# A change to a kernel

A Trainium2 kernel in raw Bass for eight cores. Each change is traced through the code before it is run; then its result is given, and at the end why.

## The inputs

From the reference program:

~~~python
kernel_name = 'mk_seq_preln_d1_jaxref_2048_3bf881'
def setup_inputs(seed: int = 0):
    np.random.seed(seed)
    _w = jnp.asarray
    def _L0_attn_setup():
        import jax, jax.numpy as jnp
        import numpy as np
        HIDDEN = 2048
        NUM_HEADS = 16
        HEAD_DIM = HIDDEN // NUM_HEADS
        RANK = 64
        BATCH = 1
        SEQ = 2048
        key = jax.random.key(seed)
        k1, k2, k3, k4, k5 = jax.random.split(key, 5)
        s_in = 0.02
        return {'hidden_states': jax.random.normal(k1, (BATCH, SEQ, HIDDEN), jnp.float32), 'Wq': jax.random.normal(k2, (RANK, HIDDEN), jnp.float32) * s_in, 'Wk': jax.random.normal(k3, (RANK, HIDDEN), jnp.float32) * s_in, 'Wv': jax.random.normal(k4, (HIDDEN, HIDDEN), jnp.float32) * s_in, 'Wo': jax.random.normal(k5, (HIDDEN, HIDDEN), jnp.float32) * s_in}
    _L0_attn_in = _L0_attn_setup()
    def _L0_ffn_setup():
        import jax, jax.numpy as jnp
        import numpy as np
        B, S, D, H = (4, 2048, 2048, 8192)
        def fwht(x):
            orig_shape = x.shape
            n = orig_shape[-1]
            x = x.reshape(-1, n)
            h = 1
            while h < n:
                xb = x.reshape(-1, n // (2 * h), 2, h)
                a = xb[:, :, 0, :]
                b = xb[:, :, 1, :]
                x = jnp.stack([a + b, a - b], axis=2).reshape(-1, n)
                h *= 2
            scale = jnp.asarray(1.0 / np.sqrt(n), dtype=x.dtype)
            return (x * scale).reshape(orig_shape)
        key = jax.random.key(seed)
        kx, k1, k2, k3 = jax.random.split(key, 4)
        x = jax.random.normal(kx, (B, S, D), dtype=jnp.float32)
        W1 = jax.random.normal(k1, (H, D), dtype=jnp.float32) * (1.0 / np.sqrt(D))
        W2 = jax.random.normal(k2, (D, H), dtype=jnp.float32) * (1.0 / np.sqrt(H))
        W3 = jax.random.normal(k3, (H, D), dtype=jnp.float32) * (1.0 / np.sqrt(D))
        return {'x': x, 'W1': W1, 'W2': W2, 'W3': W3}
    _L0_ffn_in = _L0_ffn_setup()
    _d = {
        "L0_attn_hidden_states": _L0_attn_in["hidden_states"],
        "L0_attn_Wq": _L0_attn_in["Wq"],
        "L0_attn_Wk": _L0_attn_in["Wk"],
        "L0_attn_Wv": _L0_attn_in["Wv"],
        "L0_attn_Wo": _L0_attn_in["Wo"],
        "L0_ffn_W1": _L0_ffn_in["W1"],
        "L0_ffn_W2": _L0_ffn_in["W2"],
        "L0_ffn_W3": _L0_ffn_in["W3"],
    }
    _x0 = _d["L0_attn_hidden_states"]
    _d["L0_attn_hidden_states"] = jax.random.normal(jax.random.fold_in(jax.random.key(seed), 1), (2, 4096, 2048), dtype=_x0.dtype)
    del _x0
    return _d
~~~

## The kernel

This version passes the check below.

~~~python
import numpy as np
import ml_dtypes
import concourse.bass as bass
import concourse.mybir as mybir
from concourse.bass_utils import run_bass_kernel_spmd
from contextlib import ExitStack
F32 = mybir.dt.float32
BF16 = mybir.dt.bfloat16
U8 = mybir.dt.uint8
AF = mybir.ActivationFunctionType
ALU = mybir.AluOpType
AX = mybir.AxisListType.X
D = 2048
S = 4096
HD = 8192
NJ = S // 128
NG = NJ // 4
OWN = 1024
NI = OWN // 128
NA = HD // 128
EPS = 1e-5
FWHT_SCALE = 1.0 / float(np.sqrt(HD))
KB = 1024
UNITS = [(0, 0), (1, 0), (0, 1), (1, 1)] + [(a, tt) for a in range(2, NA) for tt in range(2)]
UNIT_OF = {at: u for u, at in enumerate(UNITS)}
def build_program():
    nc = bass.Bass("TRN2", target_bir_lowering=False)
    xT = nc.dram_tensor("xT", [NJ, 128, D], F32, kind="ExternalInput").ap()
    wqkH = nc.dram_tensor("wqkH", [128, 16 * 128], F32, kind="ExternalInput").ap()
    wvH = nc.dram_tensor("wvH", [16, 128, 16 * 128], F32, kind="ExternalInput").ap()
    woH = nc.dram_tensor("woH", [4, 128, 4 * D], F32, kind="ExternalInput").ap()
    w1H = nc.dram_tensor("w1H", [NA, 128, 16 * 128], F32, kind="ExternalInput").ap()
    w3H = nc.dram_tensor("w3H", [NA, 128, 16 * 128], F32, kind="ExternalInput").ap()
    w2H = nc.dram_tensor("w2H", [64, 128, 4 * 512], F32, kind="ExternalInput").ap()
    h128_in = nc.dram_tensor("h128", [128, 128], BF16, kind="ExternalInput").ap()
    h64p_in = nc.dram_tensor("h64p", [128, 128], BF16, kind="ExternalInput").ap()
    idt_in = nc.dram_tensor("idt", [128, 128], BF16, kind="ExternalInput").ap()
    out = nc.dram_tensor("out", [OWN, D], F32, kind="ExternalOutput").ap()
    x2_dram = nc.dram_tensor("x2_scratch", [OWN, D], F32, kind="Internal").ap()
    es = ExitStack()
    with es:
        def sb(name, shape, dtype):
            return es.enter_context(nc.sbuf_tensor(name, shape, dtype))
        def sem(name):
            return es.enter_context(nc.semaphore(name))
        def sems(name, n):
            return [sem(f"{name}{i}") for i in range(n)]
        idt = sb("idt_t", [128, 128], BF16)
        h128 = sb("h128_t", [128, 128], BF16)
        h64p = sb("h64p_t", [128, 128], BF16)
        onesf = sb("onesf", [128, 1], F32)
        eps_t = sb("eps_t", [128, 1], F32)
        bn = [sb(f"bn{i}", [128, 4, 6], F32) for i in range(2)]
        mv = sb("mv", [128, NJ, 2], F32)
        lnv = sb("lnv", [128, NJ], F32)
        rstd = sb("rstd", [128, NJ], F32)
        nmr = sb("nmr", [128, NJ], F32)
        mx = sb("mx", [128, 8, NG], F32)
        m_col = sb("m_col", [128, 8], F32)
        m_bf = sb("m_bf", [128, 8], BF16)
        linv = sb("linv", [128, 8], F32)
        pacc = sb("pacc", [128, 512], F32)
        ar = sb("arena", [128, 202 * KB], U8)
        R0, R1, R2, R3 = 0, 128 * KB, 160 * KB, 192 * KB
        def carve(off, dtype, *shape):
            nb = int(np.prod(shape)) * mybir.dt.size(dtype)
            ap = ar[:, off:off + nb].bitcast(dtype)
            if len(shape) == 2:
                ap = ap.rearrange("p (c t) -> p c t", c=shape[0], t=shape[1])
            if len(shape) == 3:
                ap = ap.rearrange("p (b c t) -> p b c t", b=shape[0], c=shape[1], t=shape[2])
            return ap
        y_tok = carve(R0, BF16, 4, NJ, 512)
        wo_sb = carve(R0, BF16, 16, D)
        u_sb = carve(R0 + 64 * KB, BF16, 16, OWN)
        y2n = [carve(R0 + (96 + 4 * i) * KB, BF16, 16, 128) for i in range(2)]
        xb = [carve(R0 + (104 + 8 * i) * KB, F32, 4, 512) for i in range(3)]
        hp = carve(R0, BF16, 64, OWN)
        pt = carve(R1, BF16, NJ, 512)
        wqk = carve(R1, BF16, 16, 128)
        y2 = carve(R1, BF16, 16, OWN)
        yT = [carve(R2 + 16 * KB * i, BF16, 16, 512) for i in range(2)]
        z_sb = carve(R2, BF16, 16, OWN)
        w1_sb = [carve(R2 + 8 * KB * i, BF16, 16, 128) for i in range(4)]
        w3_sb = [carve(R2 + 8 * KB * i + 4 * KB, BF16, 16, 128) for i in range(4)]
        w2_sb = [carve(R2 + 4 * KB * i if i < 8 else R1 + 4 * KB * (i - 8), BF16, 4, 512)
                 for i in range(16)]
        kf = carve(R3, BF16, S)
        qf = carve(R3 + 8 * KB, BF16, OWN)
        wv_sb = [carve(R3, BF16, 16, 128), carve(R3 + 4 * KB, BF16, 16, 128),
                 carve(R0 + 96 * KB, BF16, 16, 128), carve(R0 + 100 * KB, BF16, 16, 128)]
        sg = [carve(R3 + KB * i, BF16, 512) for i in range(4)]
        h1s = [carve(R3 + 4 * KB + 2 * KB * i, BF16, OWN) for i in range(2)]
        x3 = [carve(R3 + 2 * KB * i, F32, 512) for i in range(4)]
        pair = [es.enter_context(nc.psum_tensor(f"pp{i}", [128, 1024], F32)) for i in range(4)]
        bank = [pair[i // 2][:, (i % 2) * 512:(i % 2 + 1) * 512] for i in range(8)]
        bank_t = [b.bitcast(BF16).rearrange("p (c t) -> p c t", c=8, t=128) for b in bank]
        bank_bf = [b.bitcast(BF16) for b in bank]
        s_cst = sem("s_cst")
        s_idt = sem("s_idt")
        s_wqk = sem("s_wqk")
        s_x = sems("s_xld", NJ)
        s_bn = sem("s_bn")
        s_mv = sem("s_mv")
        s_rs = sem("s_rs")
        s_nmr = sem("s_nmr")
        s_nmD = sem("s_nmD")
        s_nmA = sem("s_nmA")
        s_T = sem("s_T")
        s_Te = sem("s_Te")
        s_K = sem("s_K")
        s_kf = sem("s_kf")
        s_S = sem("s_S")
        s_rm = sem("s_rm")
        s_mb = sem("s_mb")
        s_tr = sem("s_tr")
        s_aug = sem("s_aug")
        s_ST = sem("s_ST")
        s_exp = sem("s_exp")
        s_ay = sem("s_ay")
        s_z = sem("s_z")
        s_lred = sem("s_lred")
        s_l = sem("s_l")
        s_linv = sem("s_linv")
        s_wv = sems("s_wv", 4)
        s_v = sem("s_v")
        s_u = sem("s_u")
        s_wo = sems("s_wo", 4)
        s_wom = sem("s_wom")
        s_xb = sems("s_xb", 3)
        s_x2 = sem("s_x2")
        s_bn2 = sem("s_bn2")
        s_mv2 = sem("s_mv2")
        s_rs2 = sem("s_rs2")
        s_y2n = sem("s_y2n")
        s_xst = sems("s_xst", 3)
        s_T2 = sem("s_T2")
        s_y2e = sem("s_y2e")
        s_w1 = sems("s_w1_", 4)
        s_w3 = sems("s_w3_", 4)
        s_g = sem("s_g")
        s_lm = sem("s_lm")
        s_silu = sem("s_silu")
        s_hid = sem("s_hid")
        s_h = sem("s_h")
        s_h1e = sem("s_h1e")
        s_sc = sems("s_sc", 2)
        s_h64 = sem("s_h64")
        s_h2e = sem("s_h2e")
        s_w2 = sems("s_w2_", 16)
        s_w2m = sem("s_w2m")
        s_dn = sem("s_dn")
        s_x2l = sems("s_x2l", 4)
        s_x3 = sem("s_x3")
        s_out = sems("s_out", 4)
        N_CST = 3
        def kf_count(g):
            return g + 1 + min(g + 1, 2)
        def pool_program(e):
            def load_x(jc):
                e.dma_start(out=y_tok[:, :, jc, :],
                            in_=xT[jc, :, :].rearrange("p (b t) -> p b t", b=4, t=512)).then_inc(s_x[jc], 16)
            for jc in range(4):
                load_x(jc)
            e.dma_start(out=wqk.rearrange("p c q -> p (c q)"), in_=wqkH[:, :]).then_inc(s_wqk, 16)
            for jc in range(4, NJ):
                load_x(jc)
            def load_wv(i):
                e.dma_start(out=wv_sb[i % 4].rearrange("p c q -> p (c q)"),
                            in_=wvH[i, :, :]).then_inc(s_wv[i % 4], 16)
            def load_wo(q):
                e.dma_start(out=wo_sb[:, 4 * q:4 * q + 4, :].rearrange("p c o -> p (c o)"),
                            in_=woH[q, :, :]).then_inc(s_wo[q], 16)
            e.wait_ge(s_ST, 32)
            load_wv(0)
            load_wv(1)
            e.wait_ge(s_ay, 20)
            load_wo(0)
            load_wo(1)
            e.wait_ge(s_ay, 24)
            load_wo(2)
            load_wo(3)
            e.wait_ge(s_ay, 32)
            load_wv(2)
            load_wv(3)
            for i in range(4, 16):
                e.wait_ge(s_v, i - 3)
                load_wv(i)
            for a in range(NA):
                if a == 0:
                    e.wait_ge(s_v, 16)
                if a >= 4:
                    e.wait_ge(s_g, UNIT_OF[a - 4, 1] + 1)
                e.dma_start(out=w1_sb[a % 4].rearrange("p c q -> p (c q)"),
                            in_=w1H[a, :, :]).then_inc(s_w1[a % 4], 16)
                if a >= 4:
                    e.wait_ge(s_lm, UNIT_OF[a - 4, 1] + 1)
                e.dma_start(out=w3_sb[a % 4].rearrange("p c q -> p (c q)"),
                            in_=w3H[a, :, :]).then_inc(s_w3[a % 4], 16)
            for q in range(64):
                if q < 8:
                    if q % 2 == 0:
                        e.wait_ge(s_g, UNIT_OF[60 + q // 2, 1] + 1)
                    else:
                        e.wait_ge(s_lm, UNIT_OF[60 + q // 2, 1] + 1)
                elif q < 16:
                    e.wait_ge(s_lm, 128)
                else:
                    ob, bq = divmod(q, 16)
                    e.wait_ge(s_w2m, (2 * ob - 1) * 16 + bq + 1)
                e.dma_start(out=w2_sb[q % 16].rearrange("p c o -> p (c o)"),
                            in_=w2H[q, :, :]).then_inc(s_w2[q % 16], 16)
        def sp_program(e):
            e.dma_start(out=idt[:, :], in_=idt_in[:, :]).then_inc(s_idt, 16)
            e.dma_start(out=h128[:, :], in_=h128_in[:, :]).then_inc(s_idt, 16)
            e.dma_start(out=h64p[:, :], in_=h64p_in[:, :]).then_inc(s_idt, 16)
            def load_xb(ic):
                e.dma_start(out=xb[ic % 3].rearrange("p b t -> p (b t)"),
                            in_=xT[ic, :, :]).then_inc(s_xb[ic % 3], 16)
            e.wait_ge(s_ay, 32)
            for ic in range(3):
                load_xb(ic)
            for ic in range(NI):
                e.wait_ge(s_x2, 4 * ic + 4)
                e.dma_start(out=x2_dram[ic * 128:(ic + 1) * 128, :],
                            in_=xb[ic % 3].rearrange("p b t -> p (b t)")).then_inc(s_xst[ic % 3], 16)
                if ic + 3 < NI:
                    e.wait_ge(s_xst[ic % 3], 16 * (ic // 3 + 1))
                    e.wait_ge(s_y2n, ic + 1)
                    load_xb(ic + 3)
            e.wait_ge(s_xst[0], 48)
            e.wait_ge(s_xst[1], 48)
            e.wait_ge(s_xst[2], 32)
            e.wait_ge(s_wom, 32)
            e.wait_ge(s_y2n, NI)
            e.wait_ge(s_T2, 2 * NI)
            for a in range(NA):
                e.wait_ge(s_h1e, UNIT_OF[a, 1] + 1)
                for s in range(2):
                    e.dma_start(out=hp[s * 64 + a:s * 64 + a + 1, :, :],
                                in_=h1s[a % 2][s * 64:(s + 1) * 64, :]).then_inc(s_sc[a % 2], 16)
            e.wait_ge(s_sc[0], 32 * 32)
            e.wait_ge(s_sc[1], 32 * 32)
            e.wait_ge(s_h, 128)
            for n in range(32):
                p, tc = divmod(n, 4)
                ob, tg = divmod(p, 2)
                tch = tg * 4 + tc
                if n >= 4:
                    e.wait_ge(s_out[n % 4], 16 * (n // 4))
                e.dma_start(out=x3[n % 4],
                            in_=x2_dram[tch * 128:(tch + 1) * 128,
                                        ob * 512:(ob + 1) * 512]).then_inc(s_x2l[n % 4], 16)
            for k in range(4):
                e.wait_ge(s_out[k], 16 * 8)
        def act_program(e):
            def rs(b):
                two = slice(2 * b, 2 * b + 2)
                e.wait_ge(s_mv, 2 * b + 2)
                e.activation(lnv[:, two], mv[:, two, 1], AF.Ln, bias=eps_t[:, :]).then_inc(s_rs, 1)
                e.wait_ge(s_rs, 2 * b + 1)
                e.activation(rstd[:, two], lnv[:, two], AF.Exp, scale=-0.5).then_inc(s_rs, 1)
            def norm_act(jc):
                e.wait_ge(s_nmr, jc // 2 + 1)
                yv = y_tok[:, :, jc, :]
                e.activation(yv, yv, AF.Identity, bias=nmr[:, jc:jc + 1],
                             scale=rstd[:, jc:jc + 1]).then_inc(s_nmA, 1)
            def t_evict(jc):
                g, j4 = divmod(jc, 4)
                if g >= 2 and j4 == 0:
                    e.wait_ge(s_K, g - 1)
                for h in range(2):
                    n = 2 * jc + h
                    e.wait_ge(s_T, n + 1)
                    e.copy(yT[g % 2][:, 8 * h:8 * h + 8, j4 * 128:(j4 + 1) * 128],
                           bank_t[n % 4]).then_inc(s_Te, 1)
            def kf_evict(g):
                e.wait_ge(s_K, g + 1)
                if g < 2:
                    e.copy(qf[0:64, g * 512:(g + 1) * 512], bank[4][0:64, :]).then_inc(s_kf, 1)
                e.copy(kf[0:64, g * 512:(g + 1) * 512], bank[4][64:128, :]).then_inc(s_kf, 1)
            e.wait_ge(s_cst, N_CST)
            for slot in range(2, NJ + 7):
                if slot % 2 == 0 and slot <= NJ:
                    rs((slot - 2) // 2)
                if slot % 2 == 1 and 3 <= slot < NJ:
                    norm_act(slot - 2)
                if 4 <= slot < NJ + 4:
                    t_evict(slot - 4)
                if slot % 4 == 2 and slot >= 10:
                    kf_evict((slot - 10) // 4)
            for hf in range(2):
                if hf == 1:
                    e.wait_ge(s_ay, 16)
                    e.wait_ge(s_lred, 8)
                for jp in range(16):
                    e.wait_ge(s_ST, 16 * hf + jp + 1)
                    e.activation(pt[:, 2 * jp:2 * jp + 2, :], pair[jp % 2][:, :],
                                 AF.Exp).then_inc(s_exp, 1)
                for dc in range(16):
                    e.wait_ge(s_ay, 16 * hf + dc + 1)
                    b = 4 + dc if dc < 4 else dc % 4
                    e.copy(z_sb[:, dc, hf * 512:(hf + 1) * 512], bank[b]).then_inc(s_z, 1)
            for i in range(16):
                e.wait_ge(s_v, i + 1)
                e.copy(u_sb[:, i, :], pair[i % 4][:, :]).then_inc(s_u, 1)
            def rs2(ic):
                e.wait_ge(s_mv2, ic + 1)
                e.activation(lnv[:, ic:ic + 1], mv[:, ic, 1:2], AF.Ln, bias=eps_t[:, :]).then_inc(s_rs2, 1)
                e.wait_ge(s_rs2, 2 * ic + 1)
                e.activation(rstd[:, ic:ic + 1], lnv[:, ic:ic + 1], AF.Exp, scale=-0.5).then_inc(s_rs2, 1)
            def y2_evict(ic):
                for h in range(2):
                    e.wait_ge(s_T2, 2 * ic + h + 1)
                    e.copy(y2[:, 8 * h:8 * h + 8, ic * 128:(ic + 1) * 128],
                           bank_t[6 + h]).then_inc(s_y2e, 1)
            rs2(0)
            for ic in range(1, NI):
                y2_evict(ic - 1)
                rs2(ic)
            def silu(u):
                e.wait_ge(s_g, u + 1)
                if u >= 4:
                    e.wait_ge(s_h, u - 3)
                e.activation(sg[u % 4], bank[u % 2], AF.Silu).then_inc(s_silu, 1)
            def h1_evict(u):
                a, tt = UNITS[u]
                e.wait_ge(s_h, u + 1)
                if a >= 2 and tt == 0:
                    e.wait_ge(s_sc[a % 2], 32 * (a // 2))
                e.copy(h1s[a % 2][:, tt * 512:(tt + 1) * 512], bank[4 + u % 2]).then_inc(s_h1e, 1)
            silu(0)
            y2_evict(NI - 1)
            for u in range(1, 128):
                silu(u)
                h1_evict(u - 1)
            h1_evict(127)
            for b in range(64):
                e.wait_ge(s_h64, b + 1)
                e.activation(hp[:, b, :], pair[2 + b % 2][:, :], AF.Copy,
                             scale=FWHT_SCALE).then_inc(s_h2e, 1)
            for n in range(32):
                p, tc = divmod(n, 4)
                ob, tg = divmod(p, 2)
                tch = tg * 4 + tc
                e.wait_ge(s_x3, n + 1)
                e.dma_start(out=out[tch * 128:(tch + 1) * 128, ob * 512:(ob + 1) * 512],
                            in_=x3[n % 4]).then_inc(s_out[n % 4], 16)
        def dve_program(e):
            e.memset(onesf[:, :], 1.0).then_inc(s_cst, 1)
            e.memset(eps_t[:, :], EPS).then_inc(s_cst, 1)
            e.memset(kf[64:65, :], 1.0).then_inc(s_cst, 1)
            def stats(jc):
                e.wait_ge(s_x[jc], 16)
                for b in range(4):
                    e.bn_stats(bn[jc % 2][:, b, :], y_tok[:, b, jc, :]).then_inc(s_bn, 1)
                e.wait_ge(s_bn, 4 * jc + 4)
                e.bn_aggr(mv[:, jc, :], bn[jc % 2][:, :, :]).then_inc(s_mv, 1)
            def norm(jc):
                e.wait_ge(s_rs, 2 * (jc // 2) + 2)
                yv = y_tok[:, :, jc, :]
                e.tensor_scalar(yv, yv, mv[:, jc, 0:1], rstd[:, jc:jc + 1],
                                ALU.subtract, ALU.mult).then_inc(s_nmD, 1)
            def neg_mean(jc):
                e.wait_ge(s_rs, 2 * (jc // 2) + 2)
                e.scalar_tensor_tensor(nmr[:, jc:jc + 1], mv[:, jc, 0:1], -1.0,
                                       rstd[:, jc:jc + 1], ALU.mult, ALU.mult).then_inc(s_nmr, 1)
            def row_max(n, ic, g, b):
                e.wait_ge(s_S, n + 1)
                e.reduce_max(mx[:, ic, g:g + 1], bank[b], axis=AX).then_inc(s_rm, 1)
            def max_row(hf, b):
                e.wait_ge(s_rm, 32 * hf + 32)
                e.reduce_max(m_col[:, 4 * hf:4 * hf + 4], mx[:, 4 * hf:4 * hf + 4, :],
                             axis=AX).then_inc(s_mb, 1)
                e.wait_ge(s_mb, 2 * hf + 1)
                e.tensor_copy(m_bf[:, 4 * hf:4 * hf + 4], m_col[:, 4 * hf:4 * hf + 4]).then_inc(s_mb, 1)
                e.wait_ge(s_tr, hf + 1)
                e.tensor_scalar_mul(qf[64:65, hf * 512:(hf + 1) * 512], bank_bf[b][0:1, 0:512],
                                    -1.0).then_inc(s_aug, 1)
            def l_reduce(hf, k):
                e.wait_ge(s_exp, 16 * hf + 16)
                if hf == 1:
                    e.wait_ge(s_l, 1)
                e.reduce_sum(pacc[:, 64 * k:64 * k + 64],
                             pt[:, :, 64 * k:64 * k + 64].rearrange("p j i -> p i j"),
                             axis=AX).then_inc(s_lred, 1)
            def l_inverse(hf):
                e.wait_ge(s_l, hf + 1)
                e.reciprocal(linv[:, 4 * hf:4 * hf + 4], bank[4][:, 0:4]).then_inc(s_linv, 1)
            for slot in range(NJ + 11):
                if slot < NJ:
                    stats(slot)
                if slot % 2 == 0 and 2 <= slot < NJ:
                    neg_mean(slot - 1)
                    norm(slot - 2)
                if slot == NJ:
                    norm(NJ - 2)
                    norm(NJ - 1)
                if slot >= 11:
                    g, ic = divmod(slot - 11, 4)
                    n = 4 * g + ic
                    row_max(n, ic, g, 5 + n % 3)
            max_row(0, 4)
            for k in range(8):
                for m in range(4 * k, 4 * k + 4):
                    row_max(32 + m, 4 + m // 8, m % 8, 4 + m % 4)
                l_reduce(0, k)
            max_row(1, 5)
            l_inverse(0)
            for k in range(8):
                l_reduce(1, k)
            l_inverse(1)
            def norm2(ic):
                e.wait_ge(s_rs2, 2 * ic + 2)
                if ic >= 2:
                    e.wait_ge(s_T2, 2 * (ic - 2) + 2)
                e.tensor_scalar(y2n[ic % 2].rearrange("p c t -> p (c t)"),
                                xb[ic % 3].rearrange("p b t -> p (b t)"),
                                mv[:, ic, 0:1], rstd[:, ic:ic + 1],
                                ALU.subtract, ALU.mult).then_inc(s_y2n, 1)
            e.wait_ge(s_v, 16)
            for ic in range(NI):
                e.wait_ge(s_xb[ic % 3], 16 * (ic // 3 + 1))
                for ob in range(4):
                    n = 4 * ic + ob
                    xv = xb[ic % 3][:, ob, :]
                    e.wait_ge(s_wom, n + 1)
                    if n == 0:
                        e.wait_ge(s_linv, 2)
                    e.scalar_tensor_tensor(xv, bank[n % 6], linv[:, ic:ic + 1], xv,
                                           ALU.mult, ALU.add).then_inc(s_x2, 1)
                    if ob == 0 and ic >= 1:
                        norm2(ic - 1)
                    e.wait_ge(s_x2, n + 1)
                    e.bn_stats(bn[ic % 2][:, ob, :], xv).then_inc(s_bn2, 1)
                e.wait_ge(s_bn2, 4 * ic + 4)
                e.bn_aggr(mv[:, ic, :], bn[ic % 2][:, :, :]).then_inc(s_mv2, 1)
            norm2(NI - 1)
            for u in range(128):
                e.wait_ge(s_silu, u + 1)
                e.wait_ge(s_lm, u + 1)
                e.tensor_tensor(sg[u % 4], sg[u % 4], bank[2 + u % 2], ALU.mult).then_inc(s_hid, 1)
            for n in range(32):
                p, tc = divmod(n, 4)
                e.wait_ge(s_dn, n + 1)
                e.wait_ge(s_x2l[n % 4], 16 * (n // 4 + 1))
                e.tensor_tensor(x3[n % 4], x3[n % 4], bank[4 * (p % 2) + tc], ALU.add).then_inc(s_x3, 1)
        def pe_program(e):
            def y_cols(jc, dc):
                return y_tok[:, dc // 4, jc, (dc % 4) * 128:(dc % 4 + 1) * 128]
            def transposes(jc):
                if jc % 2 == 0 or jc == NJ - 1:
                    e.wait_ge(s_nmD, (jc + 1) // 2 + 1)
                else:
                    e.wait_ge(s_nmA, jc // 2 + 1)
                for h in range(2):
                    n = 2 * jc + h
                    if n >= 4:
                        e.wait_ge(s_Te, n - 3)
                    for c in range(8):
                        mm = e.transpose(bank_t[n % 4][:, c, :], y_cols(jc, 8 * h + c), idt[:, :])
                    mm.then_inc(s_T, 1)
            def kq(g):
                if g == 0:
                    e.wait_ge(s_wqk, 16)
                else:
                    e.wait_ge(s_kf, kf_count(g - 1))
                e.wait_ge(s_Te, 8 * g + 8)
                for c in range(16):
                    mm = e.matmul(bank[4], wqk[:, c, :], yT[g % 2][:, c, :],
                                  start=(c == 0), stop=(c == 15))
                mm.then_inc(s_K, 1)
            def score(n, ii, j, b):
                e.matmul(bank[b], qf[0:64, ii * 128:(ii + 1) * 128], kf[0:64, j * 512:(j + 1) * 512],
                         start=True, stop=True).then_inc(s_S, 1)
            def score0(g, ic):
                n = 4 * g + ic
                if ic == 0:
                    e.wait_ge(s_kf, kf_count(g))
                if n >= 3:
                    e.wait_ge(s_rm, n - 2)
                score(n, ic, g, 5 + n % 3)
            def max_transpose(hf, b):
                e.wait_ge(s_mb, 2 * hf + 2)
                for ic in range(4):
                    mm = e.transpose(bank_bf[b][0:1, ic * 128:(ic + 1) * 128],
                                     m_bf[:, 4 * hf + ic:4 * hf + ic + 1], idt[:, :])
                mm.then_inc(s_tr, 1)
            def scores_t(hf, jp):
                if jp >= 2:
                    e.wait_ge(s_exp, 16 * hf + jp - 1)
                for h in range(2):
                    jc = 2 * jp + h
                    mm = e.matmul(bank[2 * (jp % 2) + h], kf[0:65, jc * 128:(jc + 1) * 128],
                                  qf[0:65, hf * 512:(hf + 1) * 512], start=True, stop=True)
                mm.then_inc(s_ST, 1)
            def l_matmul(hf):
                e.wait_ge(s_lred, 8 * hf + 8)
                for ic in range(4):
                    mm = e.matmul(bank[4][:, ic:ic + 1], pacc[:, ic * 128:(ic + 1) * 128], onesf[:, :],
                                  start=True, stop=True)
                mm.then_inc(s_l, 1)
            e.wait_ge(s_idt, 48)
            for jc in range(NJ):
                transposes(jc)
                if jc % 4 == 0 and jc >= 8:
                    score0(jc // 4 - 2, 0)
                    score0(jc // 4 - 2, 1)
                if jc % 4 == 1 and jc >= 8:
                    score0(jc // 4 - 2, 2)
                if jc % 4 == 1 and jc >= 4:
                    kq(jc // 4 - 1)
                if jc % 4 == 2 and jc >= 8:
                    score0(jc // 4 - 2, 3)
            for ic in range(3):
                score0(NG - 2, ic)
            kq(NG - 1)
            score0(NG - 2, 3)
            for ic in range(4):
                score0(NG - 1, ic)
            max_transpose(0, 4)
            for hf in range(2):
                e.wait_ge(s_aug, hf + 1)
                e.wait_ge(s_rm, 32 * hf + 32)
                if hf == 0:
                    e.wait_ge(s_Te, 64)
                else:
                    e.wait_ge(s_z, 14)
                scores_t(hf, 0)
                if hf == 1:
                    e.wait_ge(s_z, 16)
                    e.wait_ge(s_linv, 1)
                scores_t(hf, 1)
                for jp in range(16):
                    e.wait_ge(s_exp, 16 * hf + jp + 1)
                    for jc in (2 * jp, 2 * jp + 1):
                        for dc in range(4):
                            mm = e.matmul(bank[4 + dc], y_cols(jc, dc), pt[:, jc, :],
                                          start=(jc == 0), stop=(jc == NJ - 1))
                            if jc == NJ - 1:
                                mm.then_inc(s_ay, 1)
                    if jp + 2 < 16:
                        scores_t(hf, jp + 2)
                for dc in range(4, 16):
                    if dc >= 8:
                        e.wait_ge(s_z, 16 * hf + dc - 3)
                    for jc in range(NJ):
                        mm = e.matmul(bank[dc % 4], y_cols(jc, dc), pt[:, jc, :],
                                      start=(jc == 0), stop=(jc == NJ - 1))
                    mm.then_inc(s_ay, 1)
                    if hf == 0 and dc < 12:
                        for m in range(4 * (dc - 4), 4 * (dc - 4) + 4):
                            if m < 4:
                                e.wait_ge(s_z, m + 1)
                            else:
                                e.wait_ge(s_rm, 32 + m - 3)
                            score(32 + m, 4 + m // 8, m % 8, 4 + m % 4)
                    if hf == 0 and dc == 13:
                        e.wait_ge(s_rm, 64)
                        max_transpose(1, 5)
                    if dc == 13:
                        e.wait_ge(s_z, 16 * hf + 4)
                        l_matmul(hf)
            for i in range(16):
                e.wait_ge(s_wv[i % 4], 16 * (i // 4 + 1))
                if i == 2:
                    e.wait_ge(s_linv, 2)
                if i >= 4:
                    e.wait_ge(s_u, i - 3)
                for c in range(16):
                    if i == 0:
                        e.wait_ge(s_z, 16 + max(c + 1, 14))
                    if i == 1 and c == 0:
                        e.wait_ge(s_z, 32)
                    for hf in range(2):
                        mm = e.matmul(bank[2 * (i % 4) + hf], wv_sb[i % 4][:, c, :],
                                      z_sb[:, c, hf * 512:(hf + 1) * 512],
                                      start=(c == 0), stop=(c == 15))
                mm.then_inc(s_v, 1)
            def t2(ic):
                e.wait_ge(s_y2n, ic + 1)
                for h in range(2):
                    if ic >= 1:
                        e.wait_ge(s_y2e, 2 * (ic - 1) + h + 1)
                    for c in range(8):
                        mm = e.transpose(bank_t[6 + h][:, c, :], y2n[ic % 2][:, 8 * h + c, :], idt[:, :])
                    mm.then_inc(s_T2, 1)
            for ic in range(NI):
                for ob in range(4):
                    n = 4 * ic + ob
                    if n >= 6:
                        e.wait_ge(s_x2, n - 5)
                    for c in range(16):
                        if n == 0:
                            if c % 4 == 0:
                                e.wait_ge(s_wo[c // 4], 16)
                            e.wait_ge(s_u, max(c + 1, 13))
                        mm = e.matmul(bank[n % 6], u_sb[:, c, ic * 128:(ic + 1) * 128],
                                      wo_sb[:, c, ob * 512:(ob + 1) * 512],
                                      start=(c == 0), stop=(c == 15))
                    mm.then_inc(s_wom, 1)
                    if ob == 2 and ic >= 1:
                        t2(ic - 1)
            def had128(u):
                e.wait_ge(s_hid, u + 1)
                if u >= 2:
                    e.wait_ge(s_h1e, u - 1)
                e.matmul(bank[4 + u % 2], h128[:, :], sg[u % 4], start=True, stop=True).then_inc(s_h, 1)
            for u in range(128):
                a, tt = UNITS[u]
                e.wait_ge(s_w1[a % 4], 16 * (a // 4 + 1))
                e.wait_ge(s_y2e, 8 * tt + 8)
                if u < 2:
                    e.wait_ge(s_x2, 31 + u)
                else:
                    e.wait_ge(s_silu, u - 1)
                for c in range(16):
                    mm = e.matmul(bank[u % 2], w1_sb[a % 4][:, c, :], y2[:, c, tt * 512:(tt + 1) * 512],
                                  start=(c == 0), stop=(c == 15))
                mm.then_inc(s_g, 1)
                if u >= 1:
                    had128(u - 1)
                e.wait_ge(s_w3[a % 4], 16 * (a // 4 + 1))
                if u >= 2:
                    e.wait_ge(s_hid, u - 1)
                for c in range(16):
                    mm = e.matmul(bank[2 + u % 2], w3_sb[a % 4][:, c, :], y2[:, c, tt * 512:(tt + 1) * 512],
                                  start=(c == 0), stop=(c == 15))
                mm.then_inc(s_lm, 1)
                if u == 0:
                    t2(NI - 1)
            had128(127)
            def had64(b):
                if b >= 2:
                    e.wait_ge(s_h2e, b - 1)
                for h in range(2):
                    mm = e.matmul(bank[4 + 2 * (b % 2) + h], h64p[:, :], hp[:, b, h * 512:(h + 1) * 512],
                                  start=True, stop=True)
                mm.then_inc(s_h64, 1)
            e.wait_ge(s_sc[0], 32 * 32)
            e.wait_ge(s_sc[1], 32 * 32)
            e.wait_ge(s_silu, 128)
            e.wait_ge(s_hid, 128)
            e.wait_ge(s_h1e, 128)
            had64(0)
            had64(1)
            for p in range(8):
                ob, tg = divmod(p, 2)
                for b in range(64):
                    q = 16 * ob + b // 4
                    if b % 4 == 0:
                        e.wait_ge(s_w2[q % 16], 16 * (ob + 1))
                    if p == 0:
                        e.wait_ge(s_h2e, b + 1)
                    if p == 1 and b == 0:
                        e.wait_ge(s_h2e, 64)
                    for tc in range(4):
                        if p >= 2 and b == 0:
                            e.wait_ge(s_x3, 4 * (p - 2) + tc + 1)
                        mm = e.matmul(bank[4 * (p % 2) + tc],
                                      hp[:, b, (4 * tg + tc) * 128:(4 * tg + tc + 1) * 128],
                                      w2_sb[q % 16][:, b % 4, :], start=(b == 0), stop=(b == 63))
                        if b == 63:
                            mm.then_inc(s_dn, 1)
                    if b % 4 == 3 and b != 63:
                        mm.then_inc(s_w2m, 1)
                    if p == 0 and b + 2 < 64:
                        had64(b + 2)
        with nc.Block() as block:
            block.gpsimd(pool_program)
            block.sync(sp_program)
            block.scalar(act_program)
            block.vector(dve_program)
            block.tensor(pe_program)
    return nc
def _hadamard(n):
    h = np.array([[1.0]], dtype=np.float32)
    while h.shape[0] < n:
        h = np.block([[h, h], [h, -h]])
    return h
def prep_inputs(L0_attn_hidden_states, L0_attn_Wq, L0_attn_Wk, L0_attn_Wv,
                L0_attn_Wo, L0_ffn_W1, L0_ffn_W2, L0_ffn_W3):
    x = np.asarray(L0_attn_hidden_states)
    wqkT = np.concatenate([np.asarray(L0_attn_Wq), np.asarray(L0_attn_Wk)], axis=0).T
    wvT = np.asarray(L0_attn_Wv).T
    woT = np.asarray(L0_attn_Wo).T
    w1T = np.asarray(L0_ffn_W1).T
    w3T = np.asarray(L0_ffn_W3).T
    w2T = np.asarray(L0_ffn_W2).T
    base = {
        "wqkH": np.ascontiguousarray(
            wqkT.reshape(16, 128, 128).transpose(1, 0, 2).reshape(128, 16 * 128)),
        "wvH": np.ascontiguousarray(
            wvT.reshape(16, 128, 16, 128).transpose(2, 1, 0, 3).reshape(16, 128, 16 * 128)),
        "woH": np.ascontiguousarray(
            woT.reshape(4, 4, 128, D).transpose(0, 2, 1, 3).reshape(4, 128, 4 * D)),
        "w1H": np.ascontiguousarray(
            w1T.reshape(16, 128, NA, 128).transpose(2, 1, 0, 3).reshape(NA, 128, 16 * 128)),
        "w3H": np.ascontiguousarray(
            w3T.reshape(16, 128, NA, 128).transpose(2, 1, 0, 3).reshape(NA, 128, 16 * 128)),
        "w2H": np.ascontiguousarray(
            w2T.reshape(64, 2, 16, 4, 4, 512).transpose(4, 2, 1, 0, 3, 5).reshape(64, 128, 4 * 512)),
        "idt": np.eye(128, dtype=ml_dtypes.bfloat16),
        "h128": _hadamard(128).astype(ml_dtypes.bfloat16),
    }
    h64 = _hadamard(64)
    h64p = np.zeros((128, 128), dtype=np.float32)
    h64p[0:64, 0:64] = h64
    h64p[64:128, 64:128] = h64
    base["h64p"] = h64p.astype(ml_dtypes.bfloat16)
    in_maps = []
    for core in range(8):
        b, r = core // 4, core % 4
        m = dict(base)
        m["xT"] = np.ascontiguousarray(np.roll(x[b], -r * OWN, axis=0).reshape(NJ, 128, D))
        in_maps.append(m)
    return in_maps
def kernel(**inputs):
    in_maps = prep_inputs(**inputs)
    nc = build_program()
    res = run_bass_kernel_spmd(nc, in_maps, core_ids=list(range(8)))
    out = np.empty((2, S, D), dtype=np.float32)
    for core in range(8):
        b, r = core // 4, core % 4
        out[b, r * OWN:(r + 1) * OWN, :] = res.results[core]["out"]
    return out
~~~

## The check

Each version is built for the chip and then run in the instruction-level simulator with its race detector on. The run must end, and the outputs must be finite and agree with the reference within bounds. A version can fail by a data race, a semaphore race, a deadlock, NaN or inf, wrong values, a read of memory that it has not written, or a refusal by the build. The simulator fills memory that was never written with NaN and refuses most reads of bytes that still belong to an earlier tile.

## Change 1, to the kernel above

~~~diff
--- before.py
+++ after.py
@@ -78,6 +78,9 @@
         hp = carve(R0, BF16, 64, OWN)
         pt = carve(R1, BF16, NJ, 512)
         wqk = carve(R1, BF16, 16, 128)
+        wqk_f = carve(R1 + 4 * KB, F32, 16, 128)
+        avg = carve(R1 + 12 * KB, F32, 128)
+        kt = [carve(R1 + 13 * KB + KB * i, BF16, 4, 128) for i in range(2)]
         y2 = carve(R1, BF16, 16, OWN)
         yT = [carve(R2 + 16 * KB * i, BF16, 16, 512) for i in range(2)]
         z_sb = carve(R2, BF16, 16, OWN)
@@ -99,6 +102,8 @@
         s_cst = sem("s_cst")
         s_idt = sem("s_idt")
         s_wqk = sem("s_wqk")
+        s_wm = sem("s_wm")
+        s_wc = sem("s_wc")
         s_x = sems("s_xld", NJ)
         s_bn = sem("s_bn")
         s_mv = sem("s_mv")
@@ -109,6 +114,8 @@
         s_T = sem("s_T")
         s_Te = sem("s_Te")
         s_K = sem("s_K")
+        s_ks = sem("s_ks")
+        s_kT = sem("s_kT")
         s_kf = sem("s_kf")
         s_S = sem("s_S")
         s_rm = sem("s_rm")
@@ -153,17 +160,18 @@
         s_x2l = sems("s_x2l", 4)
         s_x3 = sem("s_x3")
         s_out = sems("s_out", 4)
-        N_CST = 3
+        N_CST = 4
+        def norm_on_act(jc):
+            return jc % 4 == 3 and jc < NJ - 1
+        def norm_rank(jc):
+            return sum(1 for k in range(jc + 1) if norm_on_act(k) == norm_on_act(jc))
         def kf_count(g):
             return g + 1 + min(g + 1, 2)
         def pool_program(e):
             def load_x(jc):
                 e.dma_start(out=y_tok[:, :, jc, :],
                             in_=xT[jc, :, :].rearrange("p (b t) -> p b t", b=4, t=512)).then_inc(s_x[jc], 16)
-            for jc in range(4):
-                load_x(jc)
-            e.dma_start(out=wqk.rearrange("p c q -> p (c q)"), in_=wqkH[:, :]).then_inc(s_wqk, 16)
-            for jc in range(4, NJ):
+            for jc in range(NJ):
                 load_x(jc)
             def load_wv(i):
                 e.dma_start(out=wv_sb[i % 4].rearrange("p c q -> p (c q)"),
@@ -211,6 +219,7 @@
                 e.dma_start(out=w2_sb[q % 16].rearrange("p c o -> p (c o)"),
                             in_=w2H[q, :, :]).then_inc(s_w2[q % 16], 16)
         def sp_program(e):
+            e.dma_start(out=wqk_f.rearrange("p c q -> p (c q)"), in_=wqkH[:, :]).then_inc(s_wqk, 16)
             e.dma_start(out=idt[:, :], in_=idt_in[:, :]).then_inc(s_idt, 16)
             e.dma_start(out=h128[:, :], in_=h128_in[:, :]).then_inc(s_idt, 16)
             e.dma_start(out=h64p[:, :], in_=h64p_in[:, :]).then_inc(s_idt, 16)
@@ -261,34 +270,50 @@
                 e.wait_ge(s_rs, 2 * b + 1)
                 e.activation(rstd[:, two], lnv[:, two], AF.Exp, scale=-0.5).then_inc(s_rs, 1)
             def norm_act(jc):
-                e.wait_ge(s_nmr, jc // 2 + 1)
+                e.wait_ge(s_nmr, jc // 4 + 1)
                 yv = y_tok[:, :, jc, :]
                 e.activation(yv, yv, AF.Identity, bias=nmr[:, jc:jc + 1],
                              scale=rstd[:, jc:jc + 1]).then_inc(s_nmA, 1)
             def t_evict(jc):
                 g, j4 = divmod(jc, 4)
                 if g >= 2 and j4 == 0:
-                    e.wait_ge(s_K, g - 1)
+                    e.wait_ge(s_K, 4 * (g - 1))
                 for h in range(2):
                     n = 2 * jc + h
                     e.wait_ge(s_T, n + 1)
                     e.copy(yT[g % 2][:, 8 * h:8 * h + 8, j4 * 128:(j4 + 1) * 128],
                            bank_t[n % 4]).then_inc(s_Te, 1)
+            def k_scale(jc):
+                g, j4 = divmod(jc, 4)
+                w = 128 if g < 2 else 64
+                e.wait_ge(s_rs, 2 * (jc // 2) + 2)
+                e.wait_ge(s_K, 2 * (jc // 2) + 2)
+                if g >= 2 and j4 == 0:
+                    e.wait_ge(s_kT, g - 1)
+                e.activation(kt[g % 2][:, j4, 0:w], bank[4][:, j4 * 128:j4 * 128 + w], AF.Identity,
+                             scale=rstd[:, jc:jc + 1]).then_inc(s_ks, 1)
             def kf_evict(g):
-                e.wait_ge(s_K, g + 1)
+                e.wait_ge(s_kT, g + 1)
+                cols = slice(g * 512, (g + 1) * 512)
                 if g < 2:
-                    e.copy(qf[0:64, g * 512:(g + 1) * 512], bank[4][0:64, :]).then_inc(s_kf, 1)
-                e.copy(kf[0:64, g * 512:(g + 1) * 512], bank[4][64:128, :]).then_inc(s_kf, 1)
+                    e.copy(qf[0:64, cols], bank_bf[5][0:64, 0:512]).then_inc(s_kf, 1)
+                    e.copy(kf[0:64, cols], bank_bf[5][64:128, 0:512]).then_inc(s_kf, 1)
+                else:
+                    e.copy(kf[0:64, cols], bank_bf[5][0:64, 0:512]).then_inc(s_kf, 1)
             e.wait_ge(s_cst, N_CST)
-            for slot in range(2, NJ + 7):
+            for slot in range(1, NJ + 2):
+                if slot <= NJ:
+                    t_evict(slot - 1)
                 if slot % 2 == 0 and slot <= NJ:
                     rs((slot - 2) // 2)
-                if slot % 2 == 1 and 3 <= slot < NJ:
-                    norm_act(slot - 2)
-                if 4 <= slot < NJ + 4:
-                    t_evict(slot - 4)
-                if slot % 4 == 2 and slot >= 10:
-                    kf_evict((slot - 10) // 4)
+                if slot % 2 == 1 and 3 <= slot <= NJ + 1:
+                    k_scale(slot - 3)
+                    k_scale(slot - 2)
+                if slot % 4 == 3 and slot >= 7:
+                    kf_evict((slot - 7) // 4)
+                if slot % 4 == 2 and 6 <= slot <= NJ:
+                    norm_act(slot - 3)
+            kf_evict(NG - 1)
             for hf in range(2):
                 if hf == 1:
                     e.wait_ge(s_ay, 16)
@@ -349,7 +374,11 @@
         def dve_program(e):
             e.memset(onesf[:, :], 1.0).then_inc(s_cst, 1)
             e.memset(eps_t[:, :], EPS).then_inc(s_cst, 1)
+            e.memset(avg, 1.0 / D).then_inc(s_cst, 1)
             e.memset(kf[64:65, :], 1.0).then_inc(s_cst, 1)
+            e.wait_ge(s_wm, 1)
+            e.tensor_tensor(wqk, wqk_f, bank[7][:, 0:128].unsqueeze(1).broadcast_to([128, 16, 128]),
+                            ALU.subtract).then_inc(s_wc, 1)
             def stats(jc):
                 e.wait_ge(s_x[jc], 16)
                 for b in range(4):
@@ -358,6 +387,7 @@
                 e.bn_aggr(mv[:, jc, :], bn[jc % 2][:, :, :]).then_inc(s_mv, 1)
             def norm(jc):
                 e.wait_ge(s_rs, 2 * (jc // 2) + 2)
+                e.wait_ge(s_T, 2 * jc + 2)
                 yv = y_tok[:, :, jc, :]
                 e.tensor_scalar(yv, yv, mv[:, jc, 0:1], rstd[:, jc:jc + 1],
                                 ALU.subtract, ALU.mult).then_inc(s_nmD, 1)
@@ -387,20 +417,22 @@
             def l_inverse(hf):
                 e.wait_ge(s_l, hf + 1)
                 e.reciprocal(linv[:, 4 * hf:4 * hf + 4], bank[4][:, 0:4]).then_inc(s_linv, 1)
-            for slot in range(NJ + 11):
-                if slot < NJ:
-                    stats(slot)
-                if slot % 2 == 0 and 2 <= slot < NJ:
-                    neg_mean(slot - 1)
-                    norm(slot - 2)
-                if slot == NJ:
-                    norm(NJ - 2)
-                    norm(NJ - 1)
-                if slot >= 11:
-                    g, ic = divmod(slot - 11, 4)
-                    n = 4 * g + ic
-                    row_max(n, ic, g, 5 + n % 3)
+            def row_max0(n):
+                row_max(n, n % 4, n // 4, 6 + n % 2)
+            for slot in range(NJ):
+                stats(slot)
+                if slot % 4 == 1 and slot >= 5:
+                    neg_mean(slot - 2)
+                if slot >= 8:
+                    row_max0(slot - 8)
+            dve_norms = [jc for jc in range(NJ) if not norm_on_act(jc)]
+            norm(dve_norms[0])
+            norm(dve_norms[1])
+            for n in range(NJ - 8, NJ):
+                row_max0(n)
             max_row(0, 4)
+            for jc in dve_norms[2:]:
+                norm(jc)
             for k in range(8):
                 for m in range(4 * k, 4 * k + 4):
                     row_max(32 + m, 4 + m // 8, m % 8, 4 + m % 4)
@@ -449,10 +481,7 @@
             def y_cols(jc, dc):
                 return y_tok[:, dc // 4, jc, (dc % 4) * 128:(dc % 4 + 1) * 128]
             def transposes(jc):
-                if jc % 2 == 0 or jc == NJ - 1:
-                    e.wait_ge(s_nmD, (jc + 1) // 2 + 1)
-                else:
-                    e.wait_ge(s_nmA, jc // 2 + 1)
+                e.wait_ge(s_x[jc], 16)
                 for h in range(2):
                     n = 2 * jc + h
                     if n >= 4:
@@ -460,16 +489,33 @@
                     for c in range(8):
                         mm = e.transpose(bank_t[n % 4][:, c, :], y_cols(jc, 8 * h + c), idt[:, :])
                     mm.then_inc(s_T, 1)
-            def kq(g):
-                if g == 0:
-                    e.wait_ge(s_wqk, 16)
-                else:
-                    e.wait_ge(s_kf, kf_count(g - 1))
-                e.wait_ge(s_Te, 8 * g + 8)
+            def center_mean():
+                e.wait_ge(s_wqk, 16)
+                e.wait_ge(s_cst, N_CST)
                 for c in range(16):
-                    mm = e.matmul(bank[4], wqk[:, c, :], yT[g % 2][:, c, :],
+                    mm = e.matmul(bank[7][:, 0:128], avg, wqk_f[:, c, :], start=(c == 0), stop=(c == 15))
+                mm.then_inc(s_wm, 1)
+            def k_tok(jc):
+                g, j4 = divmod(jc, 4)
+                w = 128 if g < 2 else 64
+                if jc == 0:
+                    e.wait_ge(s_wc, 1)
+                e.wait_ge(s_Te, 2 * jc + 2)
+                if jc >= 2 and jc % 2 == 0:
+                    e.wait_ge(s_ks, jc)
+                for c in range(16):
+                    mm = e.matmul(bank[4][:, j4 * 128:j4 * 128 + w],
+                                  yT[g % 2][:, c, j4 * 128:(j4 + 1) * 128], wqk[:, c, 128 - w:128],
                                   start=(c == 0), stop=(c == 15))
                 mm.then_inc(s_K, 1)
+            def k_transpose(g):
+                w = 128 if g < 2 else 64
+                e.wait_ge(s_ks, 4 * g + 4)
+                if g >= 1:
+                    e.wait_ge(s_kf, kf_count(g - 1))
+                for j4 in range(4):
+                    mm = e.transpose(bank_bf[5][0:w, j4 * 128:(j4 + 1) * 128], kt[g % 2][:, j4, 0:w], idt[:, :])
+                mm.then_inc(s_kT, 1)
             def score(n, ii, j, b):
                 e.matmul(bank[b], qf[0:64, ii * 128:(ii + 1) * 128], kf[0:64, j * 512:(j + 1) * 512],
                          start=True, stop=True).then_inc(s_S, 1)
@@ -477,9 +523,9 @@
                 n = 4 * g + ic
                 if ic == 0:
                     e.wait_ge(s_kf, kf_count(g))
-                if n >= 3:
-                    e.wait_ge(s_rm, n - 2)
-                score(n, ic, g, 5 + n % 3)
+                if n >= 2:
+                    e.wait_ge(s_rm, n - 1)
+                score(n, ic, g, 6 + n % 2)
             def max_transpose(hf, b):
                 e.wait_ge(s_mb, 2 * hf + 2)
                 for ic in range(4):
@@ -501,21 +547,29 @@
                                   start=True, stop=True)
                 mm.then_inc(s_l, 1)
             e.wait_ge(s_idt, 48)
-            for jc in range(NJ):
-                transposes(jc)
-                if jc % 4 == 0 and jc >= 8:
-                    score0(jc // 4 - 2, 0)
-                    score0(jc // 4 - 2, 1)
-                if jc % 4 == 1 and jc >= 8:
-                    score0(jc // 4 - 2, 2)
-                if jc % 4 == 1 and jc >= 4:
-                    kq(jc // 4 - 1)
-                if jc % 4 == 2 and jc >= 8:
-                    score0(jc // 4 - 2, 3)
-            for ic in range(3):
-                score0(NG - 2, ic)
-            kq(NG - 1)
+            center_mean()
+            for slot in range(NJ):
+                transposes(slot)
+                if slot >= 2:
+                    k_tok(slot - 2)
+                if slot % 4 == 2 and slot >= 6:
+                    k_transpose((slot - 6) // 4)
+                if slot >= 8:
+                    g, j4 = divmod(slot - 8, 4)
+                    if j4 == 0:
+                        score0(g, 0)
+                        score0(g, 1)
+                    if j4 == 1:
+                        score0(g, 2)
+                    if j4 == 2:
+                        score0(g, 3)
+            k_tok(NJ - 2)
+            score0(NG - 2, 0)
+            score0(NG - 2, 1)
+            k_tok(NJ - 1)
+            score0(NG - 2, 2)
             score0(NG - 2, 3)
+            k_transpose(NG - 1)
             for ic in range(4):
                 score0(NG - 1, ic)
             max_transpose(0, 4)
@@ -534,6 +588,8 @@
                 for jp in range(16):
                     e.wait_ge(s_exp, 16 * hf + jp + 1)
                     for jc in (2 * jp, 2 * jp + 1):
+                        if hf == 0:
+                            e.wait_ge(s_nmA if norm_on_act(jc) else s_nmD, norm_rank(jc))
                         for dc in range(4):
                             mm = e.matmul(bank[4 + dc], y_cols(jc, dc), pt[:, jc, :],
                                           start=(jc == 0), stop=(jc == NJ - 1))
~~~

### Trace

1. Hunks in order.
- New carves in R1: `wqk_f` (4–12 KiB), `avg` (12–12.5 KiB), `kt[0..1]` (13–15 KiB).
- New semaphores `s_wm`, `s_wc`, `s_ks`, `s_kT`; `N_CST` 4; `norm_on_act`, `norm_rank`.
- Pool: the cast load of `wqk` goes. SP: an F32 load of `wqk_f`.
- ACT: `norm_act` count jc//4+1, `t_evict` waits `4 * (g - 1)`, new `k_scale`, `kf_evict` reads bank 5, new slot order.
- DVE: `avg` memset, centering into `wqk`, `norm` also waits on `s_T`, scores use banks 6/7, most norms come after `max_row(0, 4)`.
- PE: transposes wait on `s_x`; `center_mean`, `k_tok`, `k_transpose`; score banks and waits; attention waits on `s_nmA`/`s_nmD`.

2. Space. `wqk` is 16·128·2 = 4 KiB, `wqk_f` 8 KiB, `avg` 512 B, each `kt` 4·128·2 = 1 KiB: no overlap, inside R1's 32 KiB. `pt` covers them later. Its first exp waits on `s_ST`, behind every `k_tok` and `k_transpose` in PE order, and the DVE reader of `wqk_f` precedes `s_wc`, which `k_tok(0)` waits on. The overlay is ordered.

3. Centering. `avg` is 1/2048, so the 16-step sum gives each column's mean over 2048 rows, in all 128 partitions of bank 7. Then x·(w − mean w) equals (x − mean x)·w; rstd is applied in `k_scale`. Is the DVE read of `wqk_f` ordered after the DMA? It waits on `s_wm`, raised after PE's `e.wait_ge(s_wqk, 16)`. `avg` is under PE's `s_cst` wait of 4, and there are four memsets. The F32 DMA on SP does not cast. The tensor_tensor has one PSUM input and writes SBUF. F32 operands for PE already occur in `l_matmul`. The `unsqueeze(1).broadcast_to` is a zero-step middle dimension; nothing printed speaks against it.

4. Transposes and yT. `transposes(jc)` reads raw y_tok after `s_x[jc]`, and bank n%4 is reused after `s_Te` n−3. For g=2, `t_evict(8)` waits on `s_K` 4, all of group 0; for g=7, 24, all of group 5. Right for a two-deep yT.

5. Bank 4. Can `k_tok` write while ACT reads the bank? `k_scale` waits `2 * (jc // 2) + 2`, so both of a pair are finished; the next even jc waits on `s_ks` ≥ jc, so both have been read. jc=0,1 → `s_K` 2; jc=2 waits `s_ks` 2; jc=30 waits 30. The odd member writes while nobody reads. A `start` clears bits across the whole 2 KiB bank, as the Trainium skill's PSUM page says, but not data, and each group completes before the next begins, so earlier columns survive.

6. kt and bank 5. `kt[g%2]` is rewritten at g≥2 after `s_kT` g−1, the transpose of group g−2. `k_transpose(g)` waits on `s_ks` 4g+4 and on `s_kf` `kf_count(g-1)`: 2, 4, 5, up to 9, matching two increments for g<2 and one after. For g<2, q is in partitions 0–63 and k in 64–127; for g≥2, columns 64–128 of `wqk` are k, landing in 0–63, as `kf_evict` reads. Output stays bf16, with each 128-element run unit-step. Shapes agree.

7. In-place normalisation. May `norm_act(3)` overwrite y_tok before transposes read it? It has no `s_T` wait of its own, but ACT slot 6 first runs `t_evict(5)`, whose `s_T` 12 covers jc=3. Its `s_nmr` 1 comes from `neg_mean(3)` in DVE slot 5, whose `s_rs` 4 implies the stats are finished. ACT norms are jc=3..27, seven; `neg_mean` runs in slots 5..29, also seven. DVE norms wait on `s_T` 2jc+2 and `s_rs`.

8. Attention reads. At hf=0 each jc waits for its rank: jc=0 → `s_nmD` 1, jc=3 → `s_nmA` 1, jc=4 → `s_nmD` 4, jc=31 → `s_nmD` 25. DVE's list 0,1,2,4,… ends with 30,31 and has 25 entries. Later reads and hf=1 follow these waits on the same queue.

9. Deadlock, middle trip g. PE slot 4g+6 `k_transpose(g)` needs `k_scale(4g+3)` in ACT slot 4g+5, which needs `k_tok(4g+3)` in PE slot 4g+5. ACT slot 4g+7 `kf_evict(g)` first needs `k_scale(4g+5)`, hence `k_tok(4g+5)` in PE slot 4g+7; that precedes PE slot 4g+8, where `score0(g, 0)` waits on kf. DVE `row_max0(4g)` is in DVE slot 4g+8, after its stats. ACT `rs` in slot 2b+2 needs DVE slot 2b+1, whose earlier row_max needs PE slots ≤ 2b, which need ACT slots ≤ 2b−1. Every chain points backwards.

10. The tail. `k_tok(30)` needs `s_ks` 30, ACT slot 31. `score0(6,0)` needs `kf_evict(6)`, the same slot, after `k_transpose(6)` in PE slot 30. `score0(6,1)`, n=25, needs `s_rm` 24, DVE slot 31's n=23. `k_tok(31)` needs `s_Te` 64, ACT slot 32, whose `rs(15)` follows. n=26 needs n=24, after two DVE norms that only wait on old counts. ACT slot 33 scales 30 and 31 for `k_transpose(7)`, then `kf_evict(7)`. `max_row(0,4)` gets 32 row maxima; the remaining norms then wait on nothing unfinished, and PE's attention waits for them before it needs second-half row maxima. It drains.

11. Banks at the hand-over. `max_transpose(0, 4)` takes bank 4 after `s_ks` 32; attention takes bank 5 after `kf_count(7)` = 10, banks 6/7 after `s_rm` 32, and bank 4 after `s_aug`. Score banks: n waits on `s_rm` n−1, the reader of n−2 with the same parity. Bank 7 starts after centering, because `k_tok(0)` waited on `s_wc`.

12. Values. Raw bf16 x has about unit scale, and q and k are rounded to bf16, as before, now after fp32 scaling; the bf16 transpose adds no rounding. Error should stay of the same size.

13. Weighing. No race, cycle or unwritten read was found. The riskiest new access is the in-place normalisation under the transposes, closed by `e.wait_ge(s_T, 2 * jc + 2)` on DVE and by the preceding `t_evict` on ACT. What remains is the builder's view of the broadcast operand. The forecast is that the version passes.

Verdict before the run: it passes the check (chance of passing: 85 in 100).

### Result

The version passed the check. It also gave the right result on a Trainium2 chip.

## Why change 1 passed

A near version failed with a data race:

~~~text
PsumBankConflict: PSUM bank conflict (core 0): Activation READ(pp2) and the earlier PE WRITE(pp2) both use PSUM bank 4, partitions 0-31, and nothing orders them: the earlier instruction is PE instruction #112 and engine Activation is only synchronized with PE instructions through #80.
Prior Instruction I-3536 :  PE Matmult out=[dt.float32@pp2_set+128:[[1024, 128], [1, 128]]] in=[dt.bfloat16@arena_set+67456:[[103424, 128], [1, 128]], dt.bfloat16@arena_set+89728:[[103424, 128], [1, 128]]] start_tensor_calc=False stop_tensor_calc=True tile_size=(128, 128) tile_position=(0, 0)  update:S[s_K]++1
[cut]
~~~

From that version to this one:

~~~diff
--- before.py
+++ after.py
@@ -288,5 +288,5 @@
                 w = 128 if g < 2 else 64
                 e.wait_ge(s_rs, 2 * (jc // 2) + 2)
-                e.wait_ge(s_K, jc + 1)
+                e.wait_ge(s_K, 2 * (jc // 2) + 2)
                 if g >= 2 and j4 == 0:
                     e.wait_ge(s_kT, g - 1)
@@ -502,6 +502,6 @@
                     e.wait_ge(s_wc, 1)
                 e.wait_ge(s_Te, 2 * jc + 2)
-                if g >= 1 and j4 == 0:
-                    e.wait_ge(s_ks, 4 * g)
+                if jc >= 2 and jc % 2 == 0:
+                    e.wait_ge(s_ks, jc)
                 for c in range(16):
                     mm = e.matmul(bank[4][:, j4 * 128:j4 * 128 + w],
~~~

The tightest new place is bank 4. The results of four 128-token blocks share it, each `k_tok` writing 128 columns, or 64 from g=2 on, while ACT's `k_scale` reads it. Distinct columns do not separate the two engines: the Trainium skill's PSUM page says that two engines on one bank and quadrant at once collide even at disjoint columns.

In the near version `k_scale(jc)` waited only for `jc + 1` on `s_K`, and `k_tok` waited on `s_ks` only at `j4 == 0`. `k_scale(0)` could therefore read while `k_tok(1)` wrote. The message fits: I-3536 writes pp2 from column 128, and its operand offsets decode to c=15 of `wqk` and of `yT[0]` at column 128, which is jc=1. The reader's line is cut, but the counts name it. `center_mean`, each `transposes` and each `k_tok` are 16 PE instructions, so #80 is the last of `k_tok(0)` and #112 the last of `k_tok(1)`; the only ACT read of bank 4 that is synchronized just through #80 is `k_scale(0)`.

Here `e.wait_ge(s_K, 2 * (jc // 2) + 2)` makes ACT wait for both writes of a pair, and `e.wait_ge(s_ks, jc)` at even jc holds the next pair until both reads are done. Both are needed: the first keeps the odd write off the even read, the second keeps the next pair's writes off both reads. In the kernel before the change `kq` filled the bank whole, and `s_K` and `s_kf` alternated the engines.

The trace in hindsight. The forecast was right. Step 5 decided it: it took the two waits with jc=0,1 at `s_K` 2, jc=2 at `s_ks` 2 and jc=30 at 30, which recount correctly and close exactly the near version's race. Step 13 named the in-place normalisation as riskiest instead; its closing lines hold as well. Recounts of `kf_count` (2, 4, 5, up to 9), the 7 ACT and 25 DVE norms, and the tail's `s_rm` 24 for n=25 agree with the code. The result settles the doubt in step 13 about the broadcast operand, and the build's acceptance of the column-sliced bank 4 output.

To carry over. When a change packs several matmul results into one PSUM bank by columns, check that waits keep the reading engine off the whole bank while any later column is written, in both directions, and not only that each reader's own columns are finished.
